# A change to a kernel

A Trainium2 kernel in raw Bass. Each change is traced through the code before it is run; then its result is given, and at the end why.

## The inputs

From the reference program:

~~~python
kernel_name = 'mk_rec_standalone_d1_rec_r8_2362e5'
_drawn_inputs = setup_inputs
def setup_inputs(seed: int=0):
    np.random.seed(seed)
    _w = jnp.asarray
    def _rec_inputs():
        import jax
        import jax.numpy as jnp
        _rk = jax.random.key(seed)
        r_x = 8.71811e-05 + 1.00005 * jax.random.normal(jax.random.fold_in(_rk, 1), (512, 39, 16), jnp.float32)
        return r_x
    r_x = _rec_inputs()
    def _L0_rec_setup():
        import jax, jax.numpy as jnp
        import numpy as np
        B, F, D = (1024, 39, 16)
        HIDDEN = [128, 128, 128]
        def _cin(x, Ws, bs):
            F0 = x.shape[1]
            h = x
            outs = []
            n = len(Ws)
            for i, (W, b) in enumerate(zip(Ws, bs)):
                L = W.shape[-1]
                Fk = h.shape[1]
                Wr = W.reshape(F0, Fk, L)
                z = jnp.einsum('bfd,bgd->bfgd', x, h)
                cur = jax.nn.relu(jnp.einsum('bfgd,fgl->bld', z, Wr) + b[None, :, None])
                if i != n - 1:
                    h = cur[:, :L // 2]
                    direct = cur[:, L // 2:]
                else:
                    direct = cur
                outs.append(direct)
            return jnp.concatenate(outs, axis=1).sum(-1)
        key = jax.random.key(seed)
        ks = jax.random.split(key, 8)
        x = jax.random.normal(ks[0], (B, F, D), dtype=jnp.float32)
        field_nums = [F]
        Ws, bs = ([], [])
        for i, L in enumerate(HIDDEN):
            fan_in = field_nums[0] * field_nums[-1]
            lim = np.sqrt(6.0 / fan_in)
            Ws.append(jax.random.uniform(ks[1 + i], (fan_in, L), jnp.float32, -lim, lim))
            bs.append(jnp.zeros((L,), jnp.float32))
            field_nums.append(L // 2)
        return {'x': x, 'W0': Ws[0], 'W1': Ws[1], 'W2': Ws[2], 'b0': bs[0], 'b1': bs[1], 'b2': bs[2]}
    _L0_rec_all = _L0_rec_setup()
    _L0_rec_in = {k: v for k, v in _L0_rec_all.items() if k in ('W0', 'W1', 'W2', 'b0', 'b1', 'b2')}
    del _L0_rec_all
    return {'r_x': r_x, 'L0_rec_W0': _L0_rec_in['W0'], 'L0_rec_W1': _L0_rec_in['W1'], 'L0_rec_W2': _L0_rec_in['W2'], 'L0_rec_b0': _L0_rec_in['b0'], 'L0_rec_b1': _L0_rec_in['b1'], 'L0_rec_b2': _L0_rec_in['b2']}
def setup_inputs(seed=0):
    import zlib
    import numpy as np
    out = dict(_drawn_inputs(seed))
    spreads = {'L0_rec_b0': (0.0, 0.1), 'L0_rec_b1': (0.0, 0.1), 'L0_rec_b2': (0.0, 0.1)}
    factors = {}
    for name, (base, spread) in spreads.items():
        noise = np.random.default_rng([zlib.crc32(name.encode()), seed]).standard_normal(out[name].shape)
        drawn = base * np.exp(spread * noise) if base else spread * noise
        out[name] = jnp.asarray(drawn.astype(out[name].dtype))
    for name, factor in factors.items():
        out[name] = (out[name] * factor).astype(out[name].dtype)
    return out
~~~

## The kernel

This version passes the check below.

~~~python
from contextlib import ExitStack
import concourse.bass as bass
from concourse import mybir
F32 = mybir.dt.float32
F32R = mybir.dt.float32r
ALU = mybir.AluOpType
ACT = mybir.ActivationFunctionType
P = 128
B = 512
D = 16
F = 39
L = 128
H = L // 2
GROUP = 2
XLOAD = 2
SPARE = F * (F + 1) // 2 - 6 * P
TILES = {0: 7, 1: 20, 2: 20}
RING = 8
HIGHS = 8
LAG = {0: 5, 1: 7, 2: 7}
Q = P // 4
VV, PP, PN, V1 = (2, 0, 0), (0, 2, 0), (0, 1, 1), (1, 0, 0)
PS = PP
MIX = {0: [VV, PN, PP, V1],
       1: [VV, PN, PP, PN, VV, PN, PP, PN, PN, PS],
       2: [PP, PN, VV, PN, PP, PN, VV, PP, PN, PS]}
HALF = F // 2
TAIL = 6
ORDER = [*range(8), 9, 8]
STEPS = ([(1, g, 0) for g in ORDER] + [(2, g, -1) for g in ORDER[TAIL:]]
         + [(0, g, 1) for g in range(4)] + [(2, g, 0) for g in ORDER[:TAIL]])
STEP = {(layer, g): s for s, (layer, g, _) in enumerate(STEPS)}
A_LAST, B_LAST, C_LAST = STEP[1, ORDER[-1]], STEP[2, ORDER[-1]], STEP[0, 3]
STEADY = 1
SUM_LATE = STEP[1, 7]
LAYER_ENDS = (A_LAST, B_LAST, C_LAST)
TOGETHER = (1, 5, 18, 21)
SPLIT_TOGETHER = ()
assert len(STEPS) % RING == 0 == len(STEPS) % HIGHS
def steps_of(i):
    if not isinstance(i, int):
        return list(range(len(STEPS)))
    return [s for s, (_, _, off) in enumerate(STEPS) if 0 <= i + off < D]
def tiles_of(layer, g):
    return min(GROUP, TILES[layer] - GROUP * g)
def from_stage(i, s):
    return isinstance(i, int) and (i < 0 or (i == 0 and STEPS[s][0] > 0))
def mix(i, s):
    layer, g, _ = STEPS[s]
    return (0, 0, tiles_of(layer, g)) if from_stage(i, s) else MIX[layer][g]
def tally(counts):
    total, at = 0, {}
    for i in range(-1, D + 1):
        for s in steps_of(i):
            total += counts(*mix(i, s))
            at[i, s] = total
    each = sum(counts(*MIX[layer][g]) for layer, g, _ in STEPS)
    def after(i, s):
        if isinstance(i, int):
            return at[i, s]
        return (i - STEADY) * each + at[STEADY, s]
    return after
groups_over = tally(lambda v, p, n: 1)
vect_over = tally(lambda v, p, n: int(v > 0))
pool_over = tally(lambda v, p, n: int(p > 0))
rounded_over = tally(lambda v, p, n: int(v + p > 0))
def slot_of(i, s):
    return (groups_over(i if isinstance(i, int) else STEADY, s) - 1) % RING
def zh_at(i, s):
    slot = (groups_over(i if isinstance(i, int) else STEADY, s) - 1) % HIGHS
    return GROUP * slot
SPLIT, NATIVE = {}, {}
for _layer in (0, 1, 2):
    for _t in range(TILES[_layer]):
        _v, _p, _n = MIX[_layer][_t // GROUP]
        assert _v + _p + _n == tiles_of(_layer, _t // GROUP)
        _to = SPLIT if _t % GROUP < _v + _p else NATIVE
        _to[_layer, _t] = len(_to)
NATIVE_OF = {layer: [t for ly, t in NATIVE if ly == layer] for layer in MIX}
SPLIT_GROUPS = {layer: sum(v + p > 0 for v, p, _ in MIX[layer]) for layer in MIX}
W2_TAIL_PARTS = TILES[2] // GROUP - TAIL + 1
W_PARTS = {layer: SPLIT_GROUPS[layer] + (layer > 0) for layer in MIX}
WIDE = XLOAD * GROUP
W1_HALVES = [(0, 2 * WIDE), (2 * WIDE, TILES[1])]
W2_HALVES = [(0, GROUP * TAIL), (GROUP * TAIL, TILES[2])]
STAGED = WIDE * (B // L)
def stage_at(layer, t):
    if layer < 2:
        return (2 + layer) * TILES[0] + t
    return 4 * STAGED + t if t < GROUP * TAIL else 3 * STAGED + t - GROUP * TAIL
assert stage_at(1, TILES[1]) <= 3 * STAGED >= stage_at(0, 0) + STAGED
W2_ORDER = [*ORDER[TAIL:], *ORDER[:TAIL]]
def pair_rows():
    owner = [p % Q if p < 3 * Q and p % Q < SPARE else None for p in range(P)]
    rest = [f for f in range(SPARE, F) for _ in range(3)]
    rest += range(SPARE, SPARE + sum(f is None for f in owner) - len(rest))
    rest = iter(sorted(rest))
    owner = [next(rest) if f is None else f for f in owner]
    wanted = [6 * owner.count(f) + (f < SPARE) - 1 for f in range(F)]
    has = [{(f + s) % F for s in range(1, F // 2 + 1)} for f in range(F)]
    for short in range(F):
        while len(has[short]) < wanted[short]:
            came, todo = {short: None}, [short]
            for v in todo:
                for u in range(F):
                    if u not in came and v in has[u]:
                        came[u] = v
                        todo.append(u)
            u = next(u for u in todo if len(has[u]) > wanted[u])
            while came[u] is not None:
                has[u].remove(came[u])
                has[came[u]].add(u)
                u = came[u]
    partner = [{} for _ in range(P)]
    for f in range(F):
        gs = [f, *sorted(has[f])]
        for p in (p for p in range(P) if owner[p] == f):
            for t in range(6):
                partner[p][t] = gs.pop()
        if f < SPARE:
            g = gs.pop()
            for k in range(3):
                partner[f + k * Q][6] = g
        assert not gs
    return owner, partner
def cin_kernel(nc, x3_rows, xr_rows, x_rows, w0a, w0b, w1, w1n, w2, w2n, b, ident_dram, out):
    with ExitStack() as ctx:
        def sb(name, shape, dt):
            return ctx.enter_context(nc.sbuf_tensor(name, shape, dt))
        def pb(name, shape):
            return ctx.enter_context(nc.psum_tensor(name, shape, F32))
        def sem(name):
            return ctx.enter_context(nc.semaphore(name))
        xb = [sb(f"xb{k}", [P, TILES[1], B], F32) for k in range(2)]
        xr = sb("xr", [P, TILES[0], B], F32)
        x3 = sb("x3", [P, B], F32)
        with nc.sbuf_tensor("z", [P, RING, GROUP, B], F32) as z:
            pass
        zl = sb("zl", [P, RING, GROUP, B], F32R)
        zh = sb("zh", [P, HIGHS * GROUP, B], F32R)
        wh = sb("wh", [P, len(SPLIT), L], F32R)
        wl = sb("wl", [P, len(SPLIT), L], F32R)
        wn = sb("wn", [P, len(NATIVE), L], F32)
        direct = sb("direct", [P, 2, B], F32)
        sums = sb("sums", [P, 2, B], F32)
        direct01, direct2, sum01, sum2 = direct[:, 0, :], direct[:, 1, :], sums[:, 0, :], sums[:, 1, :]
        bias = sb("bias", [P, 3], F32)
        less = sb("less", [P, 3], F32)
        ident = sb("ident", [P, P], F32)
        acc = {n: pb(f"acc{n}", [P, B]) for n in (0, 1, 2)}
        h = {1: pb("h_in1", [P, B]), 2: pb("h_in2", [P, B]), 0: pb("x3p", [P, B])}
        zv = pb("zv", [P, 2, B])
        z_rows = z[:].rearrange("p s k b -> p (s k) b")
        zl_rows = zl[:].rearrange("p s k b -> p (s k) b")
        stage = xb[1][:].rearrange("p t (a l) -> p (t a) l", l=L)
        x_in = [[sem(f"x_in{k}_{g}") for g in range(5)] for k in range(2)]
        xr_in = [sem(f"xr_in{g}") for g in range(2)]
        xr_first = sem("xr_first")
        x3_in = sem("x3_in")
        x3_ready = sem("x3_ready")
        w0_in, w1_in, w2_in, wn_in = sem("w0_in"), [sem(f"w1_in{k}") for k in range(2)], sem("w2_in"), sem("wn_in")
        bias_in, ident_in = sem("bias_in"), sem("ident_in")
        w0_folded, w0_native = sem("w0_folded"), sem("w0_native")
        w_rounded, w_split = sem("w_rounded"), {n: sem(f"w{n}_split") for n in (0, 1, 2)}
        z_made = sem("z_made")
        zh_ready = sem("zh_ready")
        vect_split, pool_split = sem("vect_split"), sem("pool_split")
        group_used = sem("group_used")
        h_ready = {1: sem("h1_ready"), 2: sem("h2_ready")}
        acc_read = {n: sem(f"acc{n}_read") for n in (0, 1, 2)}
        added01, added2, summed = sem("added01"), sem("added2"), sem("summed")
        blank_ready, cleared, less_ready = sem("blank_ready"), sem("cleared"), sem("less_ready")
        turned, out_done = sem("turned"), sem("out_done")
        out_ready = [sem(f"out_ready{k}") for k in range(3)]
        turned2 = [acc[2], h[2]]
        out_rows = xr[:, 0:2, :].rearrange("p a (k c) -> p (a k) c", c=2 * L)
        half_rows = B // P // 2
        block = ctx.enter_context(nc.Block())
        @block.sync
        def _(sp):
            wide = XLOAD * GROUP
            x_loads = TILES[1] // wide
            def load_x(chunk, par, q):
                sp.dma_start(xb[par][:, wide * q:wide * (q + 1), :], x_rows[chunk, q, :, :, :]).then_inc(x_in[par][q], 16)
            def load_shifted(chunk, q):
                t0, t1 = wide * q, min(wide * (q + 1), TILES[0])
                sp.dma_start(xr[:, t0:t1, :], xr_rows[chunk, :, t0:t1, :]).then_inc(xr_in[q], 16)
            def load_x3(chunk):
                sp.dma_start(x3[:], x3_rows[chunk, :, :]).then_inc(x3_in, 16)
            def iteration(i, par):
                first, last = (i == 0, i == D - 2) if isinstance(i, int) else (False, False)
                if not (first or last):
                    sp.wait_ge(x3_ready, i + 2)
                    load_x3(i + 2)
                for q in range(x_loads):
                    g = max(XLOAD * q, XLOAD * q + 1, key=ORDER.index)
                    if first and q == 0:
                        sp.wait_ge(w0_native, sum(ly == 0 for ly, _ in NATIVE))
                        sp.wait_ge(w_split[0], W_PARTS[0])
                        sp.wait_ge(group_used, groups_over(-1, C_LAST))
                    elif first and q < 3:
                        sp.wait_ge(w_split[1], W_PARTS[1])
                        sp.wait_ge(group_used, groups_over(0, A_LAST))
                    elif first:
                        sp.wait_ge(w_split[2], W_PARTS[2] if q > 3 else W2_TAIL_PARTS)
                        sp.wait_ge(group_used, groups_over(0, STEP[2, TAIL - 1] if q > 3 else A_LAST))
                    elif g < TAIL:
                        sp.wait_ge(z_made, groups_over(i - 1, STEP[2, g]))
                    else:
                        sp.wait_ge(z_made, groups_over(i, STEP[2, g]))
                    load_x(i + 1, 1 - par, q)
                if not last:
                    for q in range(2):
                        sp.wait_ge(z_made, groups_over(i, STEP[0, XLOAD * q + 1]))
                        load_shifted(i + 2, q)
            def load_weights(layer, w, t0, t1, landed):
                at = stage_at(layer, t0)
                sp.dma_start(stage[:, at:at + t1 - t0, :], w[:, t0:t1, :]).then_inc(landed, 16)
            def load_native(layer, w_native):
                at, n = NATIVE[layer, NATIVE_OF[layer][0]], len(NATIVE_OF[layer])
                assert [NATIVE[layer, t] for t in NATIVE_OF[layer]] == list(range(at, at + n))
                sp.dma_start(wn[:, at:at + n, :], w_native).then_inc(wn_in, 16)
            load_x3(0)
            sp.dma_start(xr[:, 0:GROUP, :], xr_rows[0, :, 0:GROUP, :]).then_inc(xr_first, 16)
            sp.dma_start(stage[:, 0:TILES[0], :], w0a).then_inc(w0_in, 16)
            sp.dma_start(stage[:, TILES[0]:2 * TILES[0], :], w0b).then_inc(w0_in, 16)
            sp.dma_start(xr[:, GROUP:wide, :], xr_rows[0, :, GROUP:wide, :]).then_inc(xr_in[0], 16)
            load_shifted(0, 1)
            sp.dma_start(bias[:], b).then_inc(bias_in, 16)
            load_weights(1, w1, *W1_HALVES[0], w1_in[0])
            for q in range(2):
                load_x(0, 0, q)
            load_weights(1, w1, *W1_HALVES[1], w1_in[1])
            load_x(0, 0, 2)
            sp.wait_ge(x3_ready, 1)
            load_x3(1)
            for q in range(3, x_loads):
                load_x(0, 0, q)
            for q in range(2):
                sp.wait_ge(z_made, groups_over(-1, STEP[0, XLOAD * q + 1]))
                load_shifted(1, q)
            sp.wait_ge(x3_ready, 2)
            load_x3(2)
            for t0, t1 in W2_HALVES:
                load_weights(2, w2, t0, t1, w2_in)
            load_native(1, w1n)
            load_native(2, w2n)
            sp.dma_start(ident[:], ident_dram).then_inc(ident_in, 16)
            iteration(0, 0)
            with sp.Fori(0, (D - 4) // 2) as pair:
                iteration(2 * pair + 1, 1)
                iteration(2 * pair + 2, 0)
            iteration(D - 3, 1)
            iteration(D - 2, 0)
            rows = out.rearrange("(k p) c -> p k c", p=P)
            sp.wait_ge(out_ready[0], 1)
            sp.dma_start(rows[:, :, 0:L], out_rows[:, :, 0:L]).then_inc(out_done, 16)
            for n in range(2):
                k0, k1 = half_rows * n, half_rows * (n + 1)
                sp.wait_ge(out_ready[n + 1], 1)
                sp.dma_start(rows[:, k0:k1, L:2 * L], out_rows[:, k0:k1, L:2 * L]).then_inc(out_done, 16)
            sp.wait_ge(out_done, 48)
        @block.vector
        def _(dve):
            def make(i, s, par, many=1):
                layer, g, off = STEPS[s]
                v, _, _ = mix(i, s)
                rw, n, slot = P, tiles_of(layer, g), slot_of(i, s)
                over = groups_over(i, s + many - 1)
                if many > 1:
                    assert slot + many <= RING and n == GROUP == tiles_of(layer, g + 1) and STEPS[s + 1] == (layer, g + 1, off)
                    assert mix(i, s)[0] == mix(i, s + 1)[0] == 0
                    n = many * GROUP
                if layer == 0 and isinstance(i, int) and i < 0 and g == 0:
                    dve.wait_ge(xr_first, 16)
                    dve.wait_ge(x3_ready, 1)
                elif layer == 0:
                    for q in range(g // XLOAD, (g + many - 1) // XLOAD + 1):
                        dve.wait_ge(xr_in[q], 16 * (i + 2))
                    if g == 0:
                        dve.wait_ge(x3_ready, i + 2)
                else:
                    nth = (i + off) // 2 if isinstance(i, int) else (i + off - (par + off) % 2) // 2
                    for q in range(g // XLOAD, (g + many - 1) // XLOAD + 1):
                        dve.wait_ge(x_in[(par + off) % 2][q], 16 * (nth + 1))
                    if g == 0:
                        dve.wait_ge(h_ready[layer], 2 * (i + 1))
                if v:
                    if not (isinstance(i, int) and vect_over(i, s) == 1):
                        dve.wait_ge(vect_split, vect_over(i, s) - 1)
                    to = zv[0:rw, 0:n, :]
                else:
                    if not (isinstance(i, int) and over <= RING):
                        dve.wait_ge(group_used, over - RING)
                    to = z_rows[0:rw, GROUP * slot:GROUP * slot + n, :]
                t0 = GROUP * g
                xs = xr if layer == 0 else xb[(par + off) % 2]
                dve.tensor_tensor(to, xs[0:rw, t0:t0 + n, :], h[layer][0:rw, :].unsqueeze(1).to_broadcast([rw, n, B]),
                                  ALU.mult).then_inc(z_made, many)
            def split(i, s):
                rw, slot = P, slot_of(i, s)
                dve.wait_ge(zh_ready, rounded_over(i, s))
                if s == C_LAST:
                    dve.tensor_tensor(zh[Q:2 * Q, zh_at(i, s), :], zv[Q:2 * Q, 0, :],
                                      zh[Q:2 * Q, zh_at(i, s), :].bitcast(F32), ALU.subtract).then_inc(vect_split, 1)
                    return
                dve.tensor_tensor(zl[0:rw, slot, :, :], zv[0:rw, :, :],
                                  zh[0:rw, zh_at(i, s):zh_at(i, s) + 2, :].bitcast(F32),
                                  ALU.subtract).then_inc(vect_split, 1)
            def iteration(i, par):
                split_after = {}
                for s in steps_of(i):
                    both = not (isinstance(i, int) and (i < 1 or i == D - 1))
                    if both and s in TOGETHER:
                        make(i, s, par, 2)
                    elif not (both and s - 1 in TOGETHER):
                        make(i, s, par)
                    if mix(i, s)[0]:
                        split_after[s + (1 if s != C_LAST else 0 if isinstance(i, int) and i < 1 else 2)] = s
                    if s in split_after:
                        split(i, split_after.pop(s))
                for s in split_after.values():
                    split(i, s)
            dve.memset(sums[:], 0.0).then_inc(cleared, 1)
            folded, first = stage_at(0, 0), STEP[0, 0]
            make(-1, first, 1)
            dve.wait_ge(w0_in, 32)
            for t0, t1 in ((0, GROUP), (GROUP, TILES[0])):
                dve.tensor_tensor(stage[:, folded + t0:folded + t1, :], stage[:, t0:t1, :],
                                  stage[:, TILES[0] + t0:TILES[0] + t1, :], ALU.add).then_inc(w0_folded, 1)
            for s in range(first + 1, first + 4):
                make(-1, s, 1)
            iteration(0, 0)
            with dve.Fori(0, (D - 4) // 2) as pair:
                iteration(2 * pair + 1, 1)
                iteration(2 * pair + 2, 0)
            iteration(D - 3, 1)
            iteration(D - 2, 0)
            iteration(D - 1, 1)
            iteration(D, 0)
            dve.wait_ge(group_used, groups_over(D - 1, A_LAST))
            dve.wait_ge(summed, 16 * (D - 1))
            dve.scalar_tensor_tensor(sum01[H:L, :], acc[1][H:L, :], less[H:L, 1:2], sum01[H:L, :],
                                     ALU.max, ALU.add).then_inc(added01, 1)
            dve.wait_ge(group_used, groups_over(D - 1, B_LAST))
            dve.scalar_tensor_tensor(sum2[:], acc[2][:], less[:, 2:3], sum2[:], ALU.max, ALU.add).then_inc(added2, 1)
            dve.wait_ge(added2, 2)
            dve.wait_ge(group_used, groups_over(D, B_LAST))
            for n in range(2):
                cols = slice(B // 2 * n, B // 2 * (n + 1))
                dve.scalar_tensor_tensor(sum2[:, cols], acc[0][:, cols], less[:, 2:3], sum2[:, cols],
                                         ALU.max, ALU.add).then_inc(added2, 1)
            dve.wait_ge(turned, 2)
            dve.tensor_copy(out_rows[:, 0:half_rows, L:2 * L],
                            turned2[0][:, 0:B // 2].rearrange("p (k c) -> p k c", c=L)).then_inc(out_ready[1], 1)
        @block.scalar
        def _(act):
            def round_weights(layer, groups):
                for g in groups:
                    v, p, _ = MIX[layer][g]
                    if v + p:
                        at = SPLIT[layer, GROUP * g]
                        s0 = stage_at(layer, GROUP * g)
                        act.activation(wh[:, at:at + v + p, :], stage[:, s0:s0 + v + p, :], ACT.Copy).then_inc(w_rounded, 1)
            def round_products(i, s):
                v, p, _ = mix(i, s)
                rw, slot, k = P, slot_of(i, s), v + p
                if k == 0:
                    return
                if not (isinstance(i, int) and groups_over(i, s) <= HIGHS):
                    act.wait_ge(group_used, groups_over(i, s) - HIGHS)
                act.wait_ge(z_made, groups_over(i, s))
                src = zv[0:rw, 0:k, :] if v else z[0:rw, slot, 0:k, :]
                act.activation(zh[0:rw, zh_at(i, s):zh_at(i, s) + k, :], src, ACT.Copy).then_inc(zh_ready, 1)
            def relu_out(layer, i, h_free, group, direct):
                act.wait_ge(group_used, group)
                if layer == 1 and not (isinstance(i, int) and i < 1):
                    act.wait_ge(summed, 16 * i)
                if h_free is not None:
                    act.wait_ge(z_made, h_free)
                for half in range(2):
                    act.activation(h[layer + 1][half * H:(half + 1) * H, :], acc[layer][0:H, :], ACT.Relu,
                                   bias=bias[0:H, layer:layer + 1]).then_inc(h_ready[layer + 1], 1)
                if layer == 1 and isinstance(i, int) and i == D - 1:
                    return
                act.activation(direct, acc[layer][H:L, :], ACT.Relu,
                               bias=bias[H:L, layer:layer + 1]).then_inc(acc_read[layer], 1)
            def relu_last(i):
                act.wait_ge(group_used, groups_over(i, B_LAST))
                act.wait_ge(summed, 16 * i)
                act.activation(direct2[:], acc[2][:], ACT.Relu, bias=bias[:, 2:3]).then_inc(acc_read[2], 1)
            def copy_x3(i, g_done):
                act.wait_ge(x3_in, 16 * (i + 3))
                if g_done is not None:
                    act.wait_ge(z_made, g_done)
                act.activation(h[0][:], x3[:], ACT.Copy).then_inc(x3_ready, 1)
            def iteration(i):
                number = isinstance(i, int)
                for s in steps_of(i):
                    if s == (STEP[2, 0] if number and i in (0, D - 1) else A_LAST + LAG[1]):
                        relu_out(1, i, None if number and i < 1 else groups_over(i, B_LAST),
                                 groups_over(i, A_LAST), direct01[H:L, :])
                    if s == B_LAST + LAG[2] and not (number and (i < 1 or i == D - 1)):
                        relu_last(i)
                    if s == C_LAST + LAG[0] and not (number and i > D - 2):
                        relu_out(0, i, groups_over(i, A_LAST), groups_over(i, C_LAST), direct01[0:H, :])
                    round_products(i, s)
                    if s == C_LAST and not (number and i >= D - 2):
                        copy_x3(i, groups_over(i, C_LAST))
                    if number and i == 0 and s == STEP[2, 0]:
                        act.wait_ge(w2_in, 16 * len(W2_HALVES))
                        round_weights(2, W2_ORDER)
            act.wait_ge(x3_in, 16)
            act.activation(h[0][:], x3[:], ACT.Copy).then_inc(x3_ready, 1)
            act.wait_ge(w0_folded, 2)
            round_weights(0, range(4))
            for layer, t in NATIVE:
                if layer == 0:
                    act.activation(wn[:, NATIVE[0, t], :], stage[:, stage_at(0, t), :], ACT.Copy).then_inc(w0_native, 1)
            act.wait_ge(bias_in, 16)
            act.wait_ge(group_used, groups_over(-1, C_LAST))
            for half in range(2):
                act.activation(h[1][half * H:(half + 1) * H, :], acc[0][0:H, :], ACT.Relu,
                               bias=bias[0:H, 0:1]).then_inc(h_ready[1], 1)
            act.wait_ge(cleared, 1)
            act.activation(sum01[0:H, :], acc[0][H:L, :], ACT.Relu, bias=bias[H:L, 0:1]).then_inc(acc_read[0], 1)
            copy_x3(-1, groups_over(-1, C_LAST))
            for k, (t0, t1) in enumerate(W1_HALVES):
                act.wait_ge(w1_in[k], 16)
                round_weights(1, [g for g in ORDER if t0 <= GROUP * g < t1])
            iteration(0)
            with act.Fori(0, (D - 4) // 2) as pair:
                iteration(2 * pair + 1)
                iteration(2 * pair + 2)
            iteration(D - 3)
            iteration(D - 2)
            iteration(D - 1)
            iteration(D)
            act.wait_ge(turned, 1)
            act.activation(out_rows[:, :, 0:L], acc[1][:].rearrange("p (k c) -> p k c", c=L),
                           ACT.Copy).then_inc(out_ready[0], 1)
            act.wait_ge(turned, 3)
            act.activation(out_rows[:, half_rows:2 * half_rows, L:2 * L],
                           turned2[1][:, 0:B // 2].rearrange("p (k c) -> p k c", c=L), ACT.Copy).then_inc(out_ready[2], 1)
        @block.gpsimd
        def _(pool):
            def split_weights(layer, groups, rounded):
                parts = 0
                for n, g in enumerate(groups):
                    pool.wait_ge(w_rounded, rounded + n + 1)
                    s0, at = stage_at(layer, GROUP * g), SPLIT[layer, GROUP * g]
                    v, p, _ = MIX[layer][g]
                    if (layer, g) == (0, 3):
                        r0, r1, t, k = 2 * Q, 3 * Q, 0, at
                    elif layer and g == HALF // GROUP:
                        r0, r1, t, k = H, P, 1, SPLIT[layer, HALF]
                    else:
                        r0, r1, t, k = 0, 0, 0, 0
                    if r0:
                        if parts:
                            pool.wait_ge(w_split[layer], parts)
                        pool.tensor_tensor(wh[r0:r1, k, :], stage[r0:r1, s0 + t, :], wh[r0:r1, k, :].bitcast(F32),
                                           ALU.subtract).then_inc(w_split[layer], 1)
                        parts += 1
                        pool.wait_ge(w_split[layer], parts)
                    many = {(0, 3): 0, (1, HALF // GROUP): 1, (2, HALF // GROUP): 1}.get((layer, g), v + p)
                    if many:
                        pool.tensor_tensor(wl[:, at:at + many, :], stage[:, s0:s0 + many, :],
                                           wh[:, at:at + many, :].bitcast(F32), ALU.subtract).then_inc(w_split[layer], 1)
                        parts += 1
                assert parts == W_PARTS[layer]
            def split_products(i, s):
                _, p, _ = mix(i, s)
                slot, many = slot_of(i, s), 1
                if p == 0 or s in SPLIT_TOGETHER:
                    return
                if s - 1 in SPLIT_TOGETHER:
                    assert mix(i, s - 1) == PP and slot > 0
                    p, slot, many = p + GROUP, slot - 1, 2
                pool.wait_ge(zh_ready, rounded_over(i, s))
                at = zh_at(i, s - many + 1)
                pool.tensor_tensor(zl_rows[:, GROUP * slot:GROUP * slot + p, :], z_rows[:, GROUP * slot:GROUP * slot + p, :],
                                   zh[:, at:at + p, :].bitcast(F32), ALU.subtract).then_inc(pool_split, many)
            def iteration(i):
                number = isinstance(i, int)
                for s in steps_of(i):
                    due = s == (SUM_LATE if number and i == 1 else 1) and not (number and i < 1)
                    if due:
                        pool.wait_ge(acc_read[0], i + 1)
                        pool.wait_ge(acc_read[1], i)
                        if number and i == 1:
                            pool.wait_ge(added01, 1)
                            pool.wait_ge(added2, 1)
                        else:
                            pool.wait_ge(acc_read[2], i - 1)
                            pool.wait_ge(summed, 16 * (i - 1))
                    split_products(i, s)
                    if due:
                        pool.dma_start(sums[:], direct[:], accum_op=ALU.add).then_inc(summed, 16)
            pool.memset(direct2[:], 0.0).then_inc(blank_ready, 1)
            split_weights(0, range(4), 0)
            split_weights(1, [g for t0, t1 in W1_HALVES for g in ORDER if t0 <= GROUP * g < t1], SPLIT_GROUPS[0])
            pool.wait_ge(bias_in, 16)
            pool.wait_ge(cleared, 1)
            pool.tensor_scalar(less[:], bias[:], -1.0, None, ALU.mult).then_inc(less_ready, 1)
            pool.wait_ge(less_ready, 1)
            pool.tensor_scalar(sum01[H:L, :], sum01[H:L, :], bias[H:L, 1:2], None, ALU.add).then_inc(added01, 1)
            pool.wait_ge(added01, 1)
            pool.tensor_scalar(sum2[:], sum2[:], bias[:, 2:3], bias[:, 2:3], ALU.add, ALU.add).then_inc(added2, 1)
            iteration(0)
            split_weights(2, W2_ORDER, SPLIT_GROUPS[0] + SPLIT_GROUPS[1])
            iteration(1)
            iteration(2)
            with pool.Fori(1, (D - 4) // 2) as pair:
                iteration(2 * pair + 1)
                iteration(2 * pair + 2)
            iteration(D - 3)
            iteration(D - 2)
            iteration(D - 1)
            for s in steps_of(D):
                split_products(D, s)
        @block.tensor
        def _(pe):
            def bank(i, s):
                layer, _, off = STEPS[s]
                return acc[0] if layer == 2 and isinstance(i, int) and i + off == D - 1 else acc[layer]
            def heads(i, s):
                layer, g, off = STEPS[s]
                v, p, _ = mix(i, s)
                slot, n, split = slot_of(i, s), tiles_of(layer, g), v + p
                number = isinstance(i, int)
                into = bank(i, s)
                first, last = g == 0, s in LAYER_ENDS
                if first:
                    before_it = i + 1 if layer == 0 else i
                    if into is not acc[layer]:
                        pe.wait_ge(acc_read[0], D)
                    elif not (number and before_it < 1):
                        pe.wait_ge(acc_read[layer], before_it)
                if from_stage(i, s):
                    if layer == 0:
                        pe.wait_ge(w0_folded, 1 if g == 0 else 2)
                    elif layer == 1:
                        pe.wait_ge(w1_in[GROUP * g >= W1_HALVES[1][0]], 16)
                    else:
                        pe.wait_ge(w2_in, 16 * len(W2_HALVES))
                elif number and i == 0 and layer == 0:
                    pe.wait_ge(w_split[0], W_PARTS[0])
                    pe.wait_ge(w0_native, sum(ly == 0 for ly, _ in NATIVE))
                if split and s != C_LAST:
                    pe.wait_ge(zh_ready, rounded_over(i, s))
                    for k in range(split):
                        t = GROUP * g + k
                        at, hi = SPLIT[layer, t], zh[:, zh_at(i, s) + k, :]
                        pe.matmul(into[:], wh[:, at, :], hi, start=first and k == 0, stop=False)
                        if not (layer and t == HALF):
                            pe.matmul(into[:], wl[:, at, :], hi, start=False, stop=False)
                if split == 0:
                    pe.wait_ge(z_made, groups_over(i, s))
                for k in range(split, n):
                    t = GROUP * g + k
                    if from_stage(i, s):
                        d = Q if (layer, t) == (0, 6) else H if layer and t == HALF else P
                        w = stage[0:d, stage_at(layer, t), :]
                    else:
                        d, w = P, wn[:, NATIVE[layer, t], :]
                    mm = pe.matmul(into[:], w, z[0:d, slot, k, :], start=first and k == 0, stop=last and split == 0 and k == n - 1)
                if split == 0:
                    mm.then_inc(group_used, 1)
            def lows(i, s):
                layer, g, _ = STEPS[s]
                v, p, _ = mix(i, s)
                if v:
                    pe.wait_ge(vect_split, vect_over(i, s))
                elif p:
                    pe.wait_ge(pool_split, pool_over(i, s))
                else:
                    return
                for k in range(v + p):
                    lo = zh[:, zh_at(i, s) + k, :] if s == C_LAST else zl[:, slot_of(i, s), k, :]
                    mm = pe.matmul(bank(i, s)[:], wh[:, SPLIT[layer, GROUP * g + k], :], lo,
                                   start=False, stop=s in LAYER_ENDS and k == v + p - 1)
                mm.then_inc(group_used, 1)
            def iteration(i):
                for s in steps_of(i):
                    heads(i, s)
                    lows(i, s)
            def stay_busy(count):
                for _ in range(count):
                    pe.matmul(acc[2][:], direct2[:, 0:L], direct2[:], start=True, stop=True)
            pe.wait_ge(blank_ready, 1)
            stay_busy(5)
            iteration(-1)
            stay_busy(3)
            iteration(0)
            pe.wait_ge(w_split[1], W_PARTS[1])
            pe.wait_ge(w_split[2], W_PARTS[2])
            pe.wait_ge(wn_in, 16 * 2)
            with pe.Fori(0, (D - 4) // 2) as pair:
                iteration(2 * pair + 1)
                iteration(2 * pair + 2)
            iteration(D - 3)
            iteration(D - 2)
            iteration(D - 1)
            iteration(D)
            pe.wait_ge(ident_in, 16)
            pe.wait_ge(added01, 2)
            for k in range(B // P):
                mm = pe.transpose(acc[1][:, k * L:(k + 1) * L], sum01[:, k * P:(k + 1) * P], ident[:])
            mm.then_inc(turned, 1)
            for n in range(2):
                pe.wait_ge(added2, 3 + n)
                for k in range(half_rows):
                    at = (half_rows * n + k) * P
                    mm = pe.transpose(turned2[n][:, k * L:(k + 1) * L], sum2[:, at:at + P], ident[:])
                mm.then_inc(turned, 1)
def kernel(**inputs):
    import numpy as np
    import concourse.bacc as bacc
    from concourse.bass_utils import run_bass_kernel_spmd
    xd = np.ascontiguousarray(inputs["r_x"]).transpose(2, 1, 0)
    xr_rows = np.zeros((D, P, TILES[0], B), xd.dtype)
    x3_rows = np.zeros((D, P, B), xd.dtype)
    owner, partner = pair_rows()
    for p in range(P):
        x3_rows[:, p] = xd[:, owner[p]]
        for t, g in partner[p].items():
            xr_rows[:, p, t] = xd[:, g]
    wide = XLOAD * GROUP
    x_rows = np.stack([xd[:, 0:F:2], xd[:, [*range(1, F, 2), F - 1]]], axis=1)
    x_rows = x_rows.reshape(D, 2, TILES[1] // wide, wide, B).transpose(0, 2, 1, 3, 4)
    x_rows = np.repeat(x_rows, H, axis=2)
    w0 = np.ascontiguousarray(inputs["L0_rec_W0"])
    w0a = np.zeros((P, TILES[0], L), w0.dtype)
    w0b = np.zeros((P, TILES[0], L), w0.dtype)
    for p in range(P):
        for t, g in partner[p].items():
            w0a[p, t] = w0[owner[p] * F + g]
            if g != owner[p]:
                w0b[p, t] = w0[g * F + owner[p]]
    wt = {}
    for n in (1, 2):
        w = np.ascontiguousarray(inputs[f"L0_rec_W{n}"])
        w = np.concatenate([w, w[(F - 1) * H:]]).reshape(TILES[n], P, L).transpose(1, 0, 2)
        wt[f"w{n}"], wt[f"w{n}n"] = w, w[:, NATIVE_OF[n]]
    arrays = {"x3_rows": x3_rows, "xr_rows": xr_rows, "x_rows": x_rows, "w0a": w0a, "w0b": w0b, **wt,
              "b": np.stack([inputs[f"L0_rec_b{n}"] for n in range(3)], axis=1),
              "ident": np.eye(P, dtype=np.float32)}
    arrays = {f"in_{k}": np.ascontiguousarray(v) for k, v in arrays.items()}
    nc = bacc.Bacc("TRN2", target_bir_lowering=False, num_devices=1, dynamic_dma_scratch_size=2048)
    args = [nc.dram_tensor(k, v.shape, mybir.dt.from_np(v.dtype), kind="ExternalInput").ap()
            for k, v in arrays.items()]
    args.append(nc.dram_tensor("out", (B, 2 * L), F32, kind="ExternalOutput").ap())
    cin_kernel(nc, *args)
    return run_bass_kernel_spmd(nc, [arrays], core_ids=[0]).results[0]["out"]
~~~

## The check

Each version is built for the chip and then run in the instruction-level simulator with its race detector on. The run must end, and the outputs must be finite and agree with the reference within bounds. A version can fail by a data race, a semaphore race, a deadlock, NaN or inf, wrong values, a read of memory that it has not written, or a refusal by the build. The simulator fills memory that was never written with NaN and refuses most reads of bytes that still belong to an earlier tile.

## Change 1, to the kernel above

~~~diff
--- before.py
+++ after.py
@@ -32,10 +32,10 @@
 STEP = {(layer, g): s for s, (layer, g, _) in enumerate(STEPS)}
 A_LAST, B_LAST, C_LAST = STEP[1, ORDER[-1]], STEP[2, ORDER[-1]], STEP[0, 3]
 STEADY = 1
-SUM_LATE = STEP[1, 7]
 LAYER_ENDS = (A_LAST, B_LAST, C_LAST)
 TOGETHER = (1, 5, 18, 21)
 SPLIT_TOGETHER = ()
+assert MIX[2][0] == PP
 assert len(STEPS) % RING == 0 == len(STEPS) % HIGHS
 def steps_of(i):
     if not isinstance(i, int):
@@ -47,7 +47,11 @@
     return isinstance(i, int) and (i < 0 or (i == 0 and STEPS[s][0] > 0))
 def mix(i, s):
     layer, g, _ = STEPS[s]
-    return (0, 0, tiles_of(layer, g)) if from_stage(i, s) else MIX[layer][g]
+    if from_stage(i, s):
+        return 0, 0, tiles_of(layer, g)
+    return VV if isinstance(i, int) and (i, s) == (D - 1, STEP[2, 0]) else MIX[layer][g]
+def relu_shared(layer, i):
+    return layer == 1 and isinstance(i, int) and i in (0, D - 1)
 def tally(counts):
     total, at = 0, {}
     for i in range(-1, D + 1):
@@ -307,16 +311,24 @@
                 dve.tensor_tensor(zl[0:rw, slot, :, :], zv[0:rw, :, :],
                                   zh[0:rw, zh_at(i, s):zh_at(i, s) + 2, :].bitcast(F32),
                                   ALU.subtract).then_inc(vect_split, 1)
+            def relu_half(layer, group):
+                dve.wait_ge(group_used, group)
+                dve.tensor_scalar(h[layer + 1][0:H, :], acc[layer][0:H, :], bias[0:H, layer:layer + 1], 0.0,
+                                  ALU.add, ALU.max).then_inc(h_ready[layer + 1], 1)
             def iteration(i, par):
                 split_after = {}
                 for s in steps_of(i):
+                    if s == STEP[2, 0] and relu_shared(1, i):
+                        if i > 0:
+                            dve.wait_ge(z_made, groups_over(i, B_LAST))
+                        relu_half(1, groups_over(i, A_LAST))
                     both = not (isinstance(i, int) and (i < 1 or i == D - 1))
                     if both and s in TOGETHER:
                         make(i, s, par, 2)
                     elif not (both and s - 1 in TOGETHER):
                         make(i, s, par)
                     if mix(i, s)[0]:
-                        split_after[s + (1 if s != C_LAST else 0 if isinstance(i, int) and i < 1 else 2)] = s
+                        split_after[s + (2 if s == C_LAST and not (isinstance(i, int) and i < 1) else 1)] = s
                     if s in split_after:
                         split(i, split_after.pop(s))
                 for s in split_after.values():
@@ -330,6 +342,8 @@
                                   stage[:, TILES[0] + t0:TILES[0] + t1, :], ALU.add).then_inc(w0_folded, 1)
             for s in range(first + 1, first + 4):
                 make(-1, s, 1)
+            dve.wait_ge(bias_in, 16)
+            relu_half(0, groups_over(-1, C_LAST))
             iteration(0, 0)
             with dve.Fori(0, (D - 4) // 2) as pair:
                 iteration(2 * pair + 1, 1)
@@ -373,16 +387,19 @@
                 src = zv[0:rw, 0:k, :] if v else z[0:rw, slot, 0:k, :]
                 act.activation(zh[0:rw, zh_at(i, s):zh_at(i, s) + k, :], src, ACT.Copy).then_inc(zh_ready, 1)
             def relu_out(layer, i, h_free, group, direct):
+                shared = relu_shared(layer, i)
                 act.wait_ge(group_used, group)
-                if layer == 1 and not (isinstance(i, int) and i < 1):
+                if layer == 1 and not shared:
                     act.wait_ge(summed, 16 * i)
                 if h_free is not None:
                     act.wait_ge(z_made, h_free)
-                for half in range(2):
+                for half in range(int(shared), 2):
                     act.activation(h[layer + 1][half * H:(half + 1) * H, :], acc[layer][0:H, :], ACT.Relu,
                                    bias=bias[0:H, layer:layer + 1]).then_inc(h_ready[layer + 1], 1)
-                if layer == 1 and isinstance(i, int) and i == D - 1:
+                if shared:
                     return
+                relu_direct(layer, direct)
+            def relu_direct(layer, direct):
                 act.activation(direct, acc[layer][H:L, :], ACT.Relu,
                                bias=bias[H:L, layer:layer + 1]).then_inc(acc_read[layer], 1)
             def relu_last(i):
@@ -397,7 +414,7 @@
             def iteration(i):
                 number = isinstance(i, int)
                 for s in steps_of(i):
-                    if s == (STEP[2, 0] if number and i in (0, D - 1) else A_LAST + LAG[1]):
+                    if s == (C_LAST if number and i == 0 else STEP[2, 0] if number and i == D - 1 else A_LAST + LAG[1]):
                         relu_out(1, i, None if number and i < 1 else groups_over(i, B_LAST),
                                  groups_over(i, A_LAST), direct01[H:L, :])
                     if s == B_LAST + LAG[2] and not (number and (i < 1 or i == D - 1)):
@@ -407,6 +424,9 @@
                     round_products(i, s)
                     if s == C_LAST and not (number and i >= D - 2):
                         copy_x3(i, groups_over(i, C_LAST))
+                        if number and i == 0:
+                            act.wait_ge(h_ready[2], 2)
+                            relu_direct(1, direct01[H:L, :])
                     if number and i == 0 and s == STEP[2, 0]:
                         act.wait_ge(w2_in, 16 * len(W2_HALVES))
                         round_weights(2, W2_ORDER)
@@ -419,9 +439,8 @@
                     act.activation(wn[:, NATIVE[0, t], :], stage[:, stage_at(0, t), :], ACT.Copy).then_inc(w0_native, 1)
             act.wait_ge(bias_in, 16)
             act.wait_ge(group_used, groups_over(-1, C_LAST))
-            for half in range(2):
-                act.activation(h[1][half * H:(half + 1) * H, :], acc[0][0:H, :], ACT.Relu,
-                               bias=bias[0:H, 0:1]).then_inc(h_ready[1], 1)
+            act.activation(h[1][H:2 * H, :], acc[0][0:H, :], ACT.Relu, bias=bias[0:H, 0:1]).then_inc(h_ready[1], 1)
+            act.wait_ge(h_ready[1], 2)
             act.wait_ge(cleared, 1)
             act.activation(sum01[0:H, :], acc[0][H:L, :], ACT.Relu, bias=bias[H:L, 0:1]).then_inc(acc_read[0], 1)
             copy_x3(-1, groups_over(-1, C_LAST))
@@ -484,18 +503,19 @@
             def iteration(i):
                 number = isinstance(i, int)
                 for s in steps_of(i):
-                    due = s == (SUM_LATE if number and i == 1 else 1) and not (number and i < 1)
+                    due = s == 1 and not (number and i < 1)
                     if due:
                         pool.wait_ge(acc_read[0], i + 1)
                         pool.wait_ge(acc_read[1], i)
                         if number and i == 1:
                             pool.wait_ge(added01, 1)
                             pool.wait_ge(added2, 1)
+                            pool.tensor_tensor(sum01[:], sum01[:], direct01[:], ALU.add).then_inc(summed, 16)
                         else:
                             pool.wait_ge(acc_read[2], i - 1)
                             pool.wait_ge(summed, 16 * (i - 1))
                     split_products(i, s)
-                    if due:
+                    if due and not (number and i == 1):
                         pool.dma_start(sums[:], direct[:], accum_op=ALU.add).then_inc(summed, 16)
             pool.memset(direct2[:], 0.0).then_inc(blank_ready, 1)
             split_weights(0, range(4), 0)
@@ -591,7 +611,7 @@
             pe.wait_ge(blank_ready, 1)
             stay_busy(5)
             iteration(-1)
-            stay_busy(3)
+            stay_busy(2)
             iteration(0)
             pe.wait_ge(w_split[1], W_PARTS[1])
             pe.wait_ge(w_split[2], W_PARTS[2])
~~~

### Trace

1. Hunks in order.
 - `SUM_LATE` goes and an assert on `MIX[2][0]` comes in.
 - `mix` returns `VV` at (15, 18); `relu_shared` is new.
 - DVE gains `relu_half` (reads `acc[layer][0:H]`, writes `h[layer+1][0:H]`, increments `h_ready`), called at s=18 for i=0 and i=15 and after iteration -1. The first C_LAST split moves one step later.
 - ACT's `relu_out` does only half 1 when shared. `relu_direct` is split out; at i=0 it follows `copy_x3`. The i=0 relu moves from s=18 to s=17.
 - The prologue ACT relu does only half 1, then waits `h_ready[1]` for 2.
 - Pool's first sum becomes a `tensor_tensor` at s=1 incrementing `summed` by 16.
 - `stay_busy(3)` becomes 2.

2. Step numbers. Layer 1 is s=0..9 (A_LAST=9), late layer 2 is 10..13 (B_LAST=13), layer 0 is 14..17 (C_LAST=17), early layer 2 is 18..23. Iteration 0 runs 0..9 and 14..23; iteration 15 runs 0..13 and 18..23. `MIX[2][0]` is `PP`, so the assert holds. No use of `SUM_LATE` remains.

3. Does `VV` at (15, 18) break a count? `v + p` stays 2, so `rounded_over`, `groups_over` and `SPLIT` columns keep their values. `vect_over` and `pool_over` move only from (15, 18) on, and the tally calls `mix`, so every engine sees the same numbers. The symbolic formula uses `at[1, s]` and `each` from `MIX`, and no loop trip reaches 15. At i=14 the pair (18, 19) is still Pool work, so the `many > 1` assert holds. At i=15 `both` is false.

4. Is `zv` free for it? `make(15, 18)` waits `vect_split >= vect_over - 1`, which the split of (15, 10), issued after s=11, supplies. The split of 18 runs after `make` 19 and before `make` 20, which is also `VV` and waits for it. `split` waits `zh_ready`; ACT's rounding had waited `group_used` for the count minus 8, so the `zl` slot is free too. PE's `lows` takes the `if v:` branch, and Pool sees p=0 and returns.

5. Prologue. DVE makes four groups, waits `bias_in`, then `group_used >= 4`, and writes `h[1][0:64]`. ACT waits the same count and writes `h[1][64:128]`. `make(0, 0)` waits `h_ready[1] >= 2`, so it needs both. Could PE overwrite `acc[0]` under DVE's read? PE's next layer 0 head waits `acc_read[0] >= 1`, and ACT posts that only after `act.wait_ge(h_ready[1], 2)`. That wait also covers DVE's read.

6. Operands of `relu_half`: one PSUM tensor input, fp32 output into PSUM, a `[64, 1]` SBUF pointer scalar and an immediate 0.0, all starting at partition 0. VectorE may read one PSUM tensor and write 4-byte PSUM elements. `max(acc + bias, 0)` equals the relu it replaces.

7. Iteration 0, does it hang? DVE passes `make(0, 17)`, then `relu_half` waits `group_used(0, 9) = 14`; those PE groups come from `stage` and need no ACT product. ACT at s=17 waits the same 14 and writes half 1, then rounds 17. It copies x3 on `z_made` 18, then waits `h_ready[2] >= 2`, which DVE posts before anything depending on that ACT wait. `make(0, 18)` is group 19 and waits `group_used` 11, already due, and `h_ready[2]` 2. Then `split(0, 17)` runs, since key 18 exists in iteration 0. PE's `lows(0, 17)` gets its `vect_split`. No cycle is formed.

8. Is `zh` or `zv` touched between `make(0, 17)` and its delayed split? `make(0, 18)` is native (`from_stage`), so it goes to `z_rows`. `zh` at that slot is not reused before PE posts that group. `relu_direct` posts `acc_read[1]` after `h_ready[2]` reached 2, so PE's head (1, 0) cannot overwrite `acc[1]` under DVE.

9. Iteration 15. DVE waits `z_made(15, 13)` before overwriting `h[2]`, so its earlier reads are done; ACT has the same through `h_free`. `h_ready[2]` goes from 30 to 32 and `make(15, 18)` waits 32. Only the total is waited on, so increment order between the engines does not matter. The dropped `summed` wait protected `direct01`, which this shared call does not write. The final DVE add still waits `summed >= 240`. PE's transposes into `acc[1]` wait `added01 >= 2`, posted after DVE had seen 32, hence after both reads.

10. Pool's sum at i=1. It waits `acc_read[0] >= 2`, `acc_read[1] >= 1`, `added01` 1 and `added2` 1, so both halves of `sum01` and `direct01` are written. ACT reaches s=22 of iteration 0 without Pool's iteration 1, so moving from s=7 to s=1 adds no cycle. The old DMA also added `direct2`, then zero, to `sum2`; leaving that out changes no value.

11. Does `summed` stay sound? Pool's instruction gives 16; `relu_out(1, 1)` and `relu_last(1)` wait 16 before overwriting `direct`. The DMA at i=2 waits `summed >= 16`, so it reads a finished `sum01`. `added2` was waited on earlier in Pool's queue. The Trainium skill, on DMA, asks for a dedicated semaphore that is 0 at first DMA use; here it is 16 at the first DMA. The +16 is one ordered increment ahead of that DMA, so no wait is ambiguous. Whether the builder objects is not visible; compute increments of 2 already occur in `then_inc(z_made, many)`.

12. Is there a bank conflict? DVE and ACT write `h` in different quadrants (0..63 against 64..127). But both read `acc[layer][0:H]`, same bank and quadrants, after the same `group_used`, with nothing between them. The Trainium skill's PSUM page says two engines reading one bank and quadrant at once can raise `PSUM_COLLISION` on silicon. In the memory-order sense two reads leave the bytes unchanged and neither result depends on the other. All writes of these banks are ordered on both sides (steps 5, 8, 9). This stays open to the extent that the simulator's detector counts read against read.

13. `stay_busy(2)` only removes a dummy matmul into `acc[2]`, which later starts afresh with `start=first`. `direct2` is zero until `relu_last(1)`. No semaphore is attached.

14. Weighing. Counts, waits and values close everywhere. The riskiest new access is the shared read of `acc[layer][0:H]` by DVE and ACT, first met in the prologue. `act.wait_ge(h_ready[1], 2)` and `act.wait_ge(h_ready[2], 2)` keep PE's next writes off it, while the overlap of the two reads is left to how the detector treats reads. The mixed `summed` semaphore is the lesser risk. A pass is the likelier forecast, with a reported PSUM bank conflict as the main alternative.

Verdict before the run: it passes the check (chance of passing: 68 in 100).

### Result

The version failed with a data race.

~~~text
PsumBankConflict: PSUM bank conflict (core 0): Activation READ(acc0) and the earlier DVE READ(acc0) both use PSUM bank 0, partitions 0-31, and nothing orders them: the earlier instruction is DVE instruction #8 and engine Activation is only synchronized with DVE instructions through #7.
Prior Instruction I-298 : DVE TensorScalarPtr wait:S[group_used]>=4 out=[dt.float32@h_in1_set:[[512, 64], [1, 512]]] in=[dt.float32@acc0_set:[[512, 64], [1, 512]], dt.float32@bias_set:[[3, 64], [1, 1]], 0] op0=AluOpType.add reverse0=False op1=AluOpType.max reverse1=False apply_transpose=False is_tensor_scalar_addr=False is_scalar_tensor_tensor=False is_tensor_tensor_scan=False negate_second_output=False  update:S[h1_ready]++1
Current Instruction I-928 : ACT Activation wait:S[group_used]>=4 out=[dt.float32@h_in1_set+32768:[[512, 64], [1, 512]]] in=[dt.float32@acc0_set:[[512, 64], [1, 512]], dt.float32@bias_set:[[3, 64], [1, 1]], 1, 0] func=ActivationFunctionType.Relu  update:S[h1_ready]++1
~~~

## Trying a fix

Step 12 found this fault: prologue `relu_half` (I-298) and ACT's relu (I-928) both read `acc0`, bank 0, partitions 0-31, after `group_used` 4. ACT must wait for DVE's `h_ready` increment there and at the shared `acc[1]` reads of iterations 0 and 15.

~~~diff
--- before.py
+++ after.py
@@ -394,4 +394,6 @@
                 if h_free is not None:
                     act.wait_ge(z_made, h_free)
+                if shared:
+                    act.wait_ge(h_ready[layer + 1], 2 * i + 1)
                 for half in range(int(shared), 2):
                     act.activation(h[layer + 1][half * H:(half + 1) * H, :], acc[layer][0:H, :], ACT.Relu,
@@ -440,4 +442,5 @@
             act.wait_ge(bias_in, 16)
             act.wait_ge(group_used, groups_over(-1, C_LAST))
+            act.wait_ge(h_ready[1], 1)
             act.activation(h[1][H:2 * H, :], acc[0][0:H, :], ACT.Relu, bias=bias[0:H, 0:1]).then_inc(h_ready[1], 1)
             act.wait_ge(h_ready[1], 2)
~~~

The waits are for 1, 1 and 31. Each counts DVE's increment, while ACT's own follows its wait, so neither count is ambiguous. DVE reaches each `relu_half` without needing the delayed ACT half; in iteration 0 `make(0, 17)` needs only earlier rounding. No cycle appears. The main remaining risk is a hidden fault in another part of the change, such as Pool's increment of `summed` by 16. A pass is likely. Chance of passing: 84 in 100.

The patched version stopped with an error in the simulator.

~~~text
RuntimeError: Attempt to update semaphore #140 summed in software dma but it must start at 0 and instead its value is 16
~~~

### A second try, on top of the first

The first fault is gone: no bank conflict is reported, and another that it hid now shows. The simulator refuses a software DMA update of `summed` because that semaphore holds 16 instead of 0. At i=1 the change's Pool `tensor_tensor` ends in `.then_inc(summed, 16)`; the first accumulating `dma_start` at i=2 increments the same semaphore. Step 11 saw the 16 but took ordering to be enough. The added compute increment set this off. The repair needs a separate semaphore for Pool's sum and DMA counts lowered by 16 everywhere. Keeping the `tensor_tensor` preserves the change. After sum 1 the wait is `first_summed` 1; after sum i it is `summed` at 16 * (i - 1). Since ACT's loop starts at i=1, iterations 1 and 2 are peeled, as Pool's already are.

~~~diff
--- before.py
+++ after.py
@@ -174,4 +174,10 @@
         acc_read = {n: sem(f"acc{n}_read") for n in (0, 1, 2)}
         added01, added2, summed = sem("added01"), sem("added2"), sem("summed")
+        first_summed = sem("first_summed")
+        def wait_summed(engine, i):
+            if isinstance(i, int) and i == 1:
+                engine.wait_ge(first_summed, 1)
+            else:
+                engine.wait_ge(summed, 16 * (i - 1))
         blank_ready, cleared, less_ready = sem("blank_ready"), sem("cleared"), sem("less_ready")
         turned, out_done = sem("turned"), sem("out_done")
@@ -354,5 +360,5 @@
             iteration(D, 0)
             dve.wait_ge(group_used, groups_over(D - 1, A_LAST))
-            dve.wait_ge(summed, 16 * (D - 1))
+            wait_summed(dve, D - 1)
             dve.scalar_tensor_tensor(sum01[H:L, :], acc[1][H:L, :], less[H:L, 1:2], sum01[H:L, :],
                                      ALU.max, ALU.add).then_inc(added01, 1)
@@ -391,5 +397,5 @@
                 act.wait_ge(group_used, group)
                 if layer == 1 and not shared:
-                    act.wait_ge(summed, 16 * i)
+                    wait_summed(act, i)
                 if h_free is not None:
                     act.wait_ge(z_made, h_free)
@@ -407,5 +413,5 @@
             def relu_last(i):
                 act.wait_ge(group_used, groups_over(i, B_LAST))
-                act.wait_ge(summed, 16 * i)
+                wait_summed(act, i)
                 act.activation(direct2[:], acc[2][:], ACT.Relu, bias=bias[:, 2:3]).then_inc(acc_read[2], 1)
             def copy_x3(i, g_done):
@@ -452,5 +458,7 @@
                 round_weights(1, [g for g in ORDER if t0 <= GROUP * g < t1])
             iteration(0)
-            with act.Fori(0, (D - 4) // 2) as pair:
+            iteration(1)
+            iteration(2)
+            with act.Fori(1, (D - 4) // 2) as pair:
                 iteration(2 * pair + 1)
                 iteration(2 * pair + 2)
@@ -514,8 +522,8 @@
                             pool.wait_ge(added01, 1)
                             pool.wait_ge(added2, 1)
-                            pool.tensor_tensor(sum01[:], sum01[:], direct01[:], ALU.add).then_inc(summed, 16)
+                            pool.tensor_tensor(sum01[:], sum01[:], direct01[:], ALU.add).then_inc(first_summed, 1)
                         else:
                             pool.wait_ge(acc_read[2], i - 1)
-                            pool.wait_ge(summed, 16 * (i - 1))
+                            wait_summed(pool, i - 1)
                     split_products(i, s)
                     if due and not (number and i == 1):
~~~

Only DMAs now increment `summed`, so it is 0 at the first one. Sums 2 to 15 give 224, which DVE's last wait asks for. Pool's DMA at i=2 waits `first_summed`, and ACT waits it before overwriting `direct` at i=1. Peeling leaves ACT's loop with i=3 to 12; slots agree because 24 steps divide by `RING`. The remaining risks are the numeric forms of iterations 1 and 2 and another hidden fault. A pass is likely. Chance of passing: 86 in 100.

The patched version passed the check.

The run confirms both repairs together; neither the peeling nor any one wait was tested alone, and the patched version was not run on a chip. The patch cures both faults and keeps Pool's `tensor_tensor`. It gives up the overlap of the two relu halves at all three shared places. In the first cause, "ACT must wait" is too strong: DVE waiting for ACT's read would also supply the order.

## Why change 1 failed

The rule is in the Trainium skill's PSUM page: two engines on one bank and quadrant at once collide, reads against reads included. Before the change, one queue, ACT's, made both half reads. A chip would be harmed where the reads overlap: the page measured status 1004 and wrong data for colliding ScalarE and VectorE reads.

The second fault breaks the rule that step 11 quotes, here for a software DMA: its semaphore must be 0 at its first DMA use. Before the change only DMAs incremented `summed`.

The trace in hindsight. Step 12 went wrong. It found the exact pair, wrote that both engines read `acc[layer][0:H]`, "after the same `group_used`, with nothing between them", and named the rule, but set against it that "two reads leave the bytes unchanged" and left the pair open. A collision does not depend on a changed value. The measured rule on the page it cited made a reported conflict the likelier forecast.

Step 5 proved that PE cannot overwrite `acc[0]` under DVE, which is true, but did not ask about ACT's read of the same bank. Step 14 then ranked the pair as merely the riskiest access. Its "Counts, waits and values close everywhere" was false: no wait ordered the two reads, and `summed` held 16 at its first DMA.

Step 11 went wrong too. It quoted the requirement that the semaphore be 0 at first DMA use, saw that `summed` would be 16, and answered with ordering. Unambiguous waits do not meet a requirement on the starting value. The first try's run refused exactly this; in the patched version `first_summed` takes Pool's increment.

To carry over. When a change lets two of TensorE, VectorE and ScalarE access one PSUM bank, check that their accesses either fall in different 32-partition quadrants or are ordered by a semaphore, even when both only read. When it replaces a DMA by a compute instruction, check that no compute increment reaches a software DMA's semaphore before its first DMA.
